# Retiming of the attention pipeline: preparation lead, pack, source and output-turn slots, and the start of routing

A Trainium2 kernel in raw Bass, reviewed for correctness before it was run.

## The reference

~~~python
import numpy as np
import jax
import jax.numpy as jnp
def _softmax(x, axis=-1):
    return jax.nn.softmax(x, axis=axis)
def _gelu(x):
    return jax.nn.gelu(x, approximate=True)
def _silu(x):
    return jax.nn.silu(x)
def _sigmoid(x):
    return jax.nn.sigmoid(x)
def _layernorm(x, axis=-1, eps=1e-05):
    m = jnp.mean(x, axis=axis, keepdims=True)
    v = jnp.var(x, axis=axis, keepdims=True)
    return (x - m) / jnp.sqrt(v + eps)
def _scatter_add(tgt, idx, src, axis=0):
    return tgt.at[idx].add(src)
def _segment_sum(src, seg, n):
    return jax.ops.segment_sum(src, seg, n)
kernel_name = 'mk_flamingo_gated_d1_seqx_r4_252ca5'
def setup_inputs(seed: int=0):
    np.random.seed(seed)
    _w = jnp.asarray
    def _rec_inputs():
        import jax
        import jax.numpy as jnp
        _rk = jax.random.key(seed)
        x = -0.0003929 + 0.9999 * jax.random.normal(jax.random.fold_in(_rk, 1), (16, 100, 512), jnp.float32)
        _lenS = 100 - jax.random.randint(jax.random.fold_in(_rk, 7), (16,), 0, max(1, 100 // 4) + 1, jnp.int32)
        _lenS2 = 361 - jax.random.randint(jax.random.fold_in(_rk, 8), (16,), 0, max(1, 361 // 4) + 1, jnp.int32)
        _ctx_2048P = jax.random.normal(jax.random.fold_in(_rk, 11), (16, 16, 512), jnp.float32)
        _ctx_2048c = jax.random.dirichlet(jax.random.fold_in(_rk, 511), 0.3 * jnp.ones((16,), jnp.float32), (16, 361))
        _ctx_2048t = jnp.einsum('bsk,bkd->bsd', _ctx_2048c, _ctx_2048P)
        _ctx_2048t = _ctx_2048t * jax.lax.rsqrt(jnp.mean(jnp.square(_ctx_2048t)) + 1e-12) * 0.953939
        ctx_2048 = -0.000514642 + 1.00011 * (_ctx_2048t + 0.3 * jax.random.normal(jax.random.fold_in(_rk, 611), (16, 361, 512), jnp.float32))
        _g = jax.random.normal(jax.random.fold_in(_rk, 9001), (2, 1), jnp.float32)
        _g = jnp.sign(_g) * jnp.maximum(jnp.abs(_g), 1.0) + (_g == 0) * 1.0
        g_xattn = _g[0]
        g_ffn = _g[1]
        return (x, ctx_2048, g_xattn, g_ffn)
    x, ctx_2048, g_xattn, g_ffn = _rec_inputs()
    def _L0_xattn_setup():
        import jax, jax.numpy as jnp
        import numpy as np
        DIM = 512
        NHEADS = 32
        HEAD_DIM = DIM // NHEADS
        EPS = 1e-06
        def _rmsnorm(t):
            return t * jax.lax.rsqrt(jnp.mean(t * t, axis=-1, keepdims=True) + EPS)
        key = jax.random.key(seed)
        kx, kc, kq, kk, kv = jax.random.split(key, 5)
        x = jax.random.normal(kx, (2, 1024, DIM), dtype=jnp.float32)
        context = jax.random.normal(kc, (2, 128, DIM), dtype=jnp.float32)
        std = 0.02
        Wq = jax.random.normal(kq, (DIM, DIM), dtype=jnp.float32) * std
        Wk = jax.random.normal(kk, (DIM, DIM), dtype=jnp.float32) * std
        Wv = jax.random.normal(kv, (DIM, DIM), dtype=jnp.float32) * std
        return {'x': x, 'context': context, 'Wq': Wq, 'Wk': Wk, 'Wv': Wv}
    _L0_xattn_all = _L0_xattn_setup()
    _L0_xattn_in = {k: v for k, v in _L0_xattn_all.items() if k in ('Wq', 'Wk', 'Wv')}
    del _L0_xattn_all
    def _L0_ffn_setup():
        import jax, jax.numpy as jnp
        import numpy as np
        B, S, D, F, E, K = (2, 512, 512, 1024, 8, 1)
        def _silu_mul(gu):
            g, u = jnp.split(gu, 2, axis=-1)
            return jax.nn.silu(g) * u
        def _moe_forward(hidden_states, router_w, w_gate_up, w_down, shared_gate_up, shared_down, top_k=K):
            b, s, d = hidden_states.shape
            x = hidden_states.reshape(-1, d)
            router_logits = x @ router_w.T
            topk_vals, topk_ids = jax.lax.top_k(router_logits, top_k)
            gate = jax.nn.sigmoid(topk_vals.astype(jnp.float32)).astype(x.dtype)
            xs = (x[:, None, :] * gate[:, :, None]).reshape(-1, d)
            ids_flat = topk_ids.reshape(-1)
            n_experts = w_gate_up.shape[0]
            def body(acc, inp):
                wg, wd, e = inp
                h = _silu_mul(xs @ wg)
                o = h @ wd
                mask = (ids_flat == e)[:, None]
                return (acc + jnp.where(mask, o, jnp.zeros((), o.dtype)), None)
            acc0 = jnp.zeros_like(xs)
            routed, _ = jax.lax.scan(body, acc0, (w_gate_up, w_down, jnp.arange(n_experts)))
            routed = routed.reshape(-1, top_k, d).sum(1)
            shared = _silu_mul(x @ shared_gate_up) @ shared_down
            return (routed + shared).reshape(b, s, d)
        key = jax.random.key(seed)
        ks = jax.random.split(key, 6)
        scale = 0.02
        return {'hidden_states': jax.random.normal(ks[0], (B, S, D), jnp.float32), 'router_w': jax.random.normal(ks[1], (E, D), jnp.float32) * scale, 'w_gate_up': jax.random.normal(ks[2], (E, D, 2 * F), jnp.float32) * scale, 'w_down': jax.random.normal(ks[3], (E, F, D), jnp.float32) * scale, 'shared_gate_up': jax.random.normal(ks[4], (D, 2 * F), jnp.float32) * scale, 'shared_down': jax.random.normal(ks[5], (F, D), jnp.float32) * scale}
    _L0_ffn_all = _L0_ffn_setup()
    _L0_ffn_in = {k: v for k, v in _L0_ffn_all.items() if k in ('router_w', 'w_gate_up', 'w_down', 'shared_gate_up', 'shared_down')}
    del _L0_ffn_all
    return {'x': x, 'ctx_2048': ctx_2048, 'g_xattn': g_xattn, 'g_ffn': g_ffn, 'L0_xattn_Wq': _L0_xattn_in['Wq'], 'L0_xattn_Wk': _L0_xattn_in['Wk'], 'L0_xattn_Wv': _L0_xattn_in['Wv'], 'L0_ffn_router_w': _L0_ffn_in['router_w'], 'L0_ffn_w_gate_up': _L0_ffn_in['w_gate_up'], 'L0_ffn_w_down': _L0_ffn_in['w_down'], 'L0_ffn_shared_gate_up': _L0_ffn_in['shared_gate_up'], 'L0_ffn_shared_down': _L0_ffn_in['shared_down']}
def reference(x, ctx_2048, g_xattn, g_ffn, L0_xattn_Wq, L0_xattn_Wk, L0_xattn_Wv, L0_ffn_router_w, L0_ffn_w_gate_up, L0_ffn_w_down, L0_ffn_shared_gate_up, L0_ffn_shared_down):
    import jax
    import jax.numpy as jnp
    def _L0_xattn_ref(x, context, Wq, Wk, Wv):
        import jax, jax.numpy as jnp
        import numpy as np
        DIM = 512
        NHEADS = 32
        HEAD_DIM = DIM // NHEADS
        EPS = 1e-06
        def _rmsnorm(t):
            return t * jax.lax.rsqrt(jnp.mean(t * t, axis=-1, keepdims=True) + EPS)
        b, n, _ = x.shape
        m = context.shape[1]
        q = x @ Wq.T
        k_raw = context @ Wk.T
        v_raw = context @ Wv.T
        q = q.reshape(b, n, NHEADS, HEAD_DIM).transpose(0, 2, 1, 3)
        kv = jnp.concatenate([k_raw, v_raw], axis=-1)
        kv = kv.reshape(b, m, NHEADS, HEAD_DIM, 2)
        k = kv[..., 0].transpose(0, 2, 1, 3)
        v = kv[..., 1].transpose(0, 2, 1, 3)
        q = _rmsnorm(q)
        k = _rmsnorm(k)
        scale = HEAD_DIM ** (-0.5)
        scores = jnp.einsum('bhnd,bhmd->bhnm', q, k) * scale
        attn = jax.nn.softmax(scores, axis=-1)
        out = jnp.einsum('bhnm,bhmd->bhnd', attn, v)
        return out.transpose(0, 2, 1, 3).reshape(b, n, NHEADS * HEAD_DIM)
    def _L0_ffn_ref(hidden_states, router_w, w_gate_up, w_down, shared_gate_up, shared_down):
        import jax, jax.numpy as jnp
        import numpy as np
        B, S, D, F, E, K = (2, 512, 512, 1024, 8, 1)
        def _silu_mul(gu):
            g, u = jnp.split(gu, 2, axis=-1)
            return jax.nn.silu(g) * u
        def _moe_forward(hidden_states, router_w, w_gate_up, w_down, shared_gate_up, shared_down, top_k=K):
            b, s, d = hidden_states.shape
            x = hidden_states.reshape(-1, d)
            router_logits = x @ router_w.T
            topk_vals, topk_ids = jax.lax.top_k(router_logits, top_k)
            gate = jax.nn.sigmoid(topk_vals.astype(jnp.float32)).astype(x.dtype)
            xs = (x[:, None, :] * gate[:, :, None]).reshape(-1, d)
            ids_flat = topk_ids.reshape(-1)
            n_experts = w_gate_up.shape[0]
            def body(acc, inp):
                wg, wd, e = inp
                h = _silu_mul(xs @ wg)
                o = h @ wd
                mask = (ids_flat == e)[:, None]
                return (acc + jnp.where(mask, o, jnp.zeros((), o.dtype)), None)
            acc0 = jnp.zeros_like(xs)
            routed, _ = jax.lax.scan(body, acc0, (w_gate_up, w_down, jnp.arange(n_experts)))
            routed = routed.reshape(-1, top_k, d).sum(1)
            shared = _silu_mul(x @ shared_gate_up) @ shared_down
            return (routed + shared).reshape(b, s, d)
        return _moe_forward(hidden_states, router_w, w_gate_up, w_down, shared_gate_up, shared_down)
    x = x + jnp.tanh(g_xattn[0]) * _L0_xattn_ref(_layernorm(x, axis=-1), ctx_2048, L0_xattn_Wq, L0_xattn_Wk, L0_xattn_Wv)
    x = x + jnp.tanh(g_ffn[0]) * _L0_ffn_ref(_layernorm(x, axis=-1), L0_ffn_router_w, L0_ffn_w_gate_up, L0_ffn_w_down, L0_ffn_shared_gate_up, L0_ffn_shared_down)
    return x
_drawn_inputs = setup_inputs
def setup_inputs(seed=0):
    import zlib
    import numpy as np
    out = dict(_drawn_inputs(seed))
    spreads = {}
    factors = {}
    for name, (base, spread) in spreads.items():
        noise = np.random.default_rng([zlib.crc32(name.encode()), seed]).standard_normal(out[name].shape)
        drawn = base * np.exp(spread * noise) if base else spread * noise
        out[name] = jnp.asarray(drawn.astype(out[name].dtype))
    for name, factor in factors.items():
        out[name] = (out[name] * factor).astype(out[name].dtype)
    return out
~~~

## The kernel before

This version passed the check below.

Parts that the change does not touch are left out, as marked.

~~~python
from contextlib import ExitStack
import concourse.bass as bass
from concourse import mybir
F32 = mybir.dt.float32
F32R = mybir.dt.float32r
F16 = mybir.dt.float16
I32 = mybir.dt.int32
U32 = mybir.dt.uint32
ALU = mybir.AluOpType
ACT = mybir.ActivationFunctionType
AX = mybir.AxisListType
MULT, ADD, SUB = ALU.mult, ALU.add, ALU.subtract
P = 128
LN_EPS = 1e-5
RMS_EPS = 1e-6
RSQRT_MAGIC = 0x5F3759DF
RSQRT_STEPS = 10
RMS_EVENTS = 1 + RSQRT_STEPS
HD = 16
GH = 4
HW = 2 * HD
LEAD = 18
PLACE = (0, 1, 3, 2)
TILE = (0, 1, 3, 2)
VALUE_AT = (0, 2, 5)
HEADS_AT = (1, 3, 6, 4)
PROJECTION_TILE = (0, 0, 1, 1, 3, 2, 2)
SRC_SLOTS = (-3, 0, 6, 13)
WEIGHT_SLOTS = (-7, 0, 1, 1, 12, 13)
RMS_SLOTS = (16, 19, 26)
RMS_TILES = (slice(0, 2), slice(3, 4), slice(2, 3))
RMS_OF = (0, 0, 2, 1)
PACK_SLOTS = (18, 19, 28, 21)
PACK_T_SLOTS = ((22,), (24,), (32,), (26, 27))
PACK_T_AT = (0, 1, 4, 2)
PV_SLOT = 3
OUT_SLOTS = (14, 28)
X_PARTS = ((0, 1), (1, 4), (4, 8), (8, 12), (12, 16))
X_SLOTS = (None, -14, 4, 28, 52)
ROUTE_SLOT = 364
X1_SLOT = 8
PAIR = ((0, 0), (0, 1), (1, 0))
CT = 4
FQ = 256
KF = FQ // P
NT = 2
TR = 112
SLOTS = NT * TR
ROUTE_V = 19
ROUTE_STEPS = 15
class Waits:
    def __init__(self, engine):
        self.engine, self.seen = engine, {}
    def wait_ge(self, sem, value):
        if value > self.seen.get(sem.name, 0):
            self.engine.wait_ge(sem, value)
            self.seen[sem.name] = value
class Kernel:
    pass
def carver(arena):
    offset = 0
    def carve(rows, shape, dt):
        nonlocal offset
        count = 1
        for n in shape:
            count *= n
        words = -(-count * mybir.dt.size(dt) // 4)
        view = arena[0:rows, offset:offset + words]
        offset += words
        assert offset <= arena.shape[1]
        if dt != arena.dtype:
            view = view.bitcast(dt)[:, 0:count]
        if len(shape) == 1:
            return view
        names = " ".join("abcd"[:len(shape)])
        return view.rearrange(f"p ({names}) -> p {names}", **dict(zip("abcd", shape)))
    return carve
def lay_out(k, nc, stack):
    def sem(name):
        return stack.enter_context(nc.semaphore(name))
    def sb(name, shape, dt, scope=stack):
        return scope.enter_context(nc.sbuf_tensor(name, shape, dt))
    k.bank = [stack.enter_context(nc.psum_tensor(f"bank{i}", [P, 512], F32)) for i in range(4)]
    k.score_banks = stack.enter_context(nc.psum_tensor("score_banks", [P, 4, 512], F32))
    k.bank += [k.score_banks[:, i, :] for i in range(4)]
    N, B, D, KD, H = k.N, k.B, k.D, k.KD, k.H
    k.ident32 = sb("ident32", [P, P], F32)
    k.ident16 = sb("ident16", [P, P], F16)
    k.gates = sb("gates", [P, 2], F32)
    k.x_all = sb("x_all", [N, B, D], F32)
    k.ln_raw = sb("ln_raw", [N, B, 6], F32)
    k.ln_mv = sb("ln_mv", [N, B, 2], F32)
    k.ln_var = sb("ln_var", [N, B], F32)
    k.ln_rstd = sb("ln_rstd", [N, B], F32)
    k.ln_tmp = sb("ln_tmp", [N, B], F32)
    arena_r = sb("arena_f32r", [P, 2 * 3 * KD * D + 2 * 2 * KD * P + 32], F32R)
    arena = sb("arena_f32", [P, 2 * KD * k.M + (1 + 1 + k.NMT + 1) * D], F32)
    carve_r, carve = carver(arena_r), carver(arena)
    scope = ExitStack()
    with scope:
        def buf(name, shape, dt):
            return sb(name, shape, dt, scope)
        k.wqT = [carve_r(P, [KD, D], F32R) for _ in range(2)]
        k.wkvT = [carve_r(P, [KD, 2, D], F32R) for _ in range(2)]
        k.ctx_raw = [carve(P, [KD, k.M], F32) for _ in range(2)]
        k.srcT = [[carve_r(P, [KD, P], F32R) for _ in range(2)] for _ in range(2)]
        k.xn = carve(N, [D], F32)
        k.square = carve(P, [D], F32)
        k.k_raw = carve(P, [k.NMT, D], F32)
        k.q_raw = carve(N, [D], F32)
        k.sumsq = [buf(f"sumsq{i}", [P, k.NMT + 1, H], F32) for i in range(2)]
        k.rms = [buf(f"rms{i}", [P, k.NMT + 1, H], F32) for i in range(2)]
        k.rms_tmp = buf("rms_tmp", [P, k.NMT + 1, H], F32)
        k.normed = [buf(f"normed{i}", [P, D], F32) for i in range(2)]
        k.k_pack = [buf(f"k_pack{t}", [P, H, HW], F16) for t in range(k.NMT)]
        k.q_pack = buf("q_pack", [N, 2, H, HW], F16)
        k.kT = [buf(f"kT{i}", [P, H // GH, k.NMT * P], F16) for i in range(2)]
        k.qT = [buf(f"qT{i}", [P, 2, H // GH, N], F16) for i in range(2)]
        k.w_stage = [buf(f"w_stage{i}", [P, KD, D], F32) for i in range(2)]
        k.values = [buf(f"values{i}", [P, k.NMT, H, HD + 1], F32) for i in range(3)]
        k.probs = [buf(f"probs{i}", [P, GH, GH, N], F32) for i in range(2)]
        k.outT = [buf(f"outT{i}", [P, 4, N], F32) for i in range(2)]
        k.heads_out = buf("heads_out", [N, H // 2, HD], F32)
        k.inv_sum = buf("inv_sum", [N, H], F32)
    E, CW, NCH, MS = k.E, k.CW, k.NCH, k.MAX_SWEEPS
    PART = KD * FQ
    carve_r, carve = carver(arena_r), carver(arena)
    def late(name, shape, dt):
        return sb(name, shape, dt)
    k.w_raw = [carve(P, [PART], F32) for _ in range(2)]
    k.w_split = [[[carve_r(P, [PART], F32R) for _ in range(2)] for _ in range(3)]]
    k.xnT = [[carve_r(P, [KD, CW], F32R) for _ in range(2)] for _ in range(2)]
    k.wrT = [carve_r(P, [KD, P], F32R) for _ in range(2)]
    k.rows = [carve(P, [D], F32) for _ in range(4)]
    k.logitsT = carve(E, [CW], F32)
    k.logits = carve(N, [CT, E], F32)
    k.top = carve(N, [CT, E], F32)
    k.top_index = carve(N, [CT, E], U32)
    k.expert = carve(N, [CT], F32)
    k.gate = carve(N, [CT], F32)
    k.gate_rstd = carve(N, [CT], F32)
    k.onehot = carve(N, [CT, E], F16)
    k.counted = carve(N, [2, E], F16)
    k.chunk_count = carve(N, [E], F32)
    k.place = carve(N, [CT, E], F32)
    k.slot_f = carve(N, [CT], F32)
    k.slot = carve(N, [B], I32)
    k.token_id = carve(N, [B], I32)
    k.columns = carve(N, [E], F32)
    k.list_base = carve(N, [E], F32)
    k.before = carve(N, [N], F16)
    k.ones16 = carve(N, [N], F16)
    k.sweep_edges = carve(1, [MS], F32)
    k.sweeps_f = carve(1, [2], F32)
    k.sweeps = carve(1, [1], I32)
    k.none_fill = carve(P, [E * k.CAP // P], I32)
    k.list_ids = carve(P, [E, NT], I32)
    k.w_raw += [late(f"w_raw{i}", [P, PART], F32) for i in range(2, 4)]
    k.xnT += [[late(f"xnT_{p}{c}", [P, KD, CW], F32R) for p in ("hi", "lo")] for c in range(2, NCH)]
    k.w_split += [[[late(f"w{n}{s}_{p}", [P, PART], F32R) for p in ("hi", "lo")]
                   for n in ("gate", "up", "down")] for s in range(1, 3)]
    k.hT = [[late("hT_hi0", [P, KF, CW], F32R), late("hT_lo0", [P, KF, CW], F32R)],
            [late("hT_hi1", [P, KF, CW], F32R), carve_r(P, [KF, CW], F32R)]]
    k.hidden = [carve(P, [CW], F32) for _ in range(2)]
    k.y_rows = [late(f"y_rows{i}", [P, D], F32) for i in range(NT)]
    lay_out_semaphores(k, sem)
def lay_out_semaphores(k, sem):
    k.x_in = [sem(f"x_in{i}") for i in range(len(X_PARTS))]
    k.ctx_in = [sem(f"ctx_in{i}") for i in ("_even", "_odd", "_rest")]
    k.weights_in = [sem(f"weights_in{i}") for i in range(4)]
    k.gates_in, k.router_in, k.lists_cleared, k.table_out, k.x2_out = (
        sem(n) for n in ("gates_in", "router_in", "lists_cleared", "table_out", "x2_out"))
    k.rows_out = [sem(f"rows_out{i}") for i in range(4)]
    k.gates_ready, k.ident32_made, k.ident16_made, k.constants_made = (
        sem(n) for n in ("gates_ready", "ident32_made", "ident16_made", "constants_made"))
    k.w_high, k.w_low = (sem(n) for n in ("w_high", "w_low"))
    k.ln_v, k.xn_made = (sem(n) for n in ("ln_v", "xn_made"))
    k.src_turned, k.src_high, k.src_low, k.projected = (
        sem(n) for n in ("src_turned", "src_high", "src_low", "projected"))
    k.v_copied, k.raw_copied, k.squared, k.summed = (
        sem(n) for n in ("v_copied", "raw_copied", "squared", "summed"))
    k.rms_v, k.scaled = (sem(n) for n in ("rms_v", "scaled"))
    k.pack_high, k.pack_low, k.pack_turned, k.kt_copied = (
        sem(n) for n in ("pack_high", "pack_low", "pack_turned", "kt_copied"))
    k.scored, k.exped, k.weighted, k.outs_cleared, k.outs_taken, k.out_turned, k.finish_v, k.x1_made = (
        sem(n) for n in ("scored", "exped", "weighted", "outs_cleared", "outs_taken", "out_turned",
                         "finish_v", "x1_made"))
    k.moe_constants, k.router_zero, k.router_turned, k.router_high, k.router_low = (
        sem(n) for n in ("moe_constants", "router_zero", "router_turned", "router_high", "router_low"))
    k.rt_normal, k.rt_turned, k.rt_high, k.rt_low, k.rt_small = (
        sem(n) for n in ("rt_normal", "rt_turned", "rt_high", "rt_low", "rt_small"))
    k.logits_made, k.logits_copied, k.logits_turned, k.gate_tanh, k.ranked, k.xs_made = (
        sem(n) for n in ("logits_made", "logits_copied", "logits_turned", "gate_tanh", "ranked", "xs_made"))
    k.counts_made, k.sweeps_v = (sem(n) for n in ("counts_made", "sweeps_v"))
    k.shared_down, k.x2_made, k.y_cleared = (sem(n) for n in ("shared_down", "x2_made", "y_cleared"))
    k.first = sweep_semaphores(sem, "first", it0=16, u0=4)
    k.again = sweep_semaphores(sem, "again", it0=0, u0=0)
class Sweep:
    pass
def sweep_semaphores(sem, name, it0, u0):
    r = Sweep()
    r.name, r.it0, r.u0 = name, it0, u0
    r.w_in = [sem(f"{name}_w_in{i}") for i in range(4)]
    r.w_high, r.w_low = sem(f"{name}_w_high"), sem(f"{name}_w_low")
    r.gu, r.silu, r.mult = sem(f"{name}_gu"), sem(f"{name}_silu"), sem(f"{name}_mult")
    r.h_high, r.h_low, r.routed_down = (sem(f"{name}_{n}") for n in ("h_high", "h_low", "routed_down"))
    r.ids_in = sem(f"{name}_ids_in")
    r.rows_in = [sem(f"{name}_rows_in{i}") for i in range(4)]
    r.xt_turned, r.xt_high, r.xt_low = (sem(f"{name}_{n}") for n in ("xt_turned", "xt_high", "xt_low"))
    r.residual_in = [sem(f"{name}_residual_in{i}") for i in range(NT)]
    r.y_added = sem(f"{name}_y_added")
    r.y_out = [sem(f"{name}_y_out{i}") for i in range(NT)]
    return r
def preparing(k, s):
    return [(b, s - prep_start(b)) for b in range(k.B) if -4 <= s - prep_start(b) < 40]
def prep_start(b):
    return 24 * (b - 2) + LEAD
def scoring(k, s):
    return [(b, s - 24 * b) for b in range(k.B) if 0 <= s - 24 * b < 40]
def unit_at(k, s):
    return (s // 24, s % 24 // 12, s % 12 // 4) if 0 <= s < 24 * k.B and s % 4 == 0 else None
def turn_order(k):
    order = []
    for s in range(k.first_slot, k.last_slot):
        for b, j in preparing(k, s):
            order += [("src", b)] if j == SRC_SLOTS[2] else []
            order += [("pack", b, t, half) for t in range(4) for half in range(len(PACK_T_SLOTS[t]))
                      if j == PACK_T_SLOTS[t][half]]
        for b, i in scoring(k, s):
            order += [("out", b, z) for z in range(2) if i == OUT_SLOTS[z]]
    return order, {name: n for n, name in enumerate(order)}
def projection_end(i):
    return (12 * i + 11) * 24 // 84
def taken_slot(i):
    return projection_end(i) + 1
def pe_attention(k):
    PE, w = k.PE, Waits(k.PE)
    for s in range(k.first_slot, k.last_slot):
        if unit_at(k, s + 1):
            pe_scores(k, PE, w, s + 1)
        for b, j in preparing(k, s):
            if j == SRC_SLOTS[2]:
                pe_turn_source(k, PE, w, b)
            for n in range(84):
                if n * 24 // 84 == j:
                    pe_project(k, PE, w, b, n)
            for t in range(4):
                for half in range(len(PACK_T_SLOTS[t])):
                    if j == PACK_T_SLOTS[t][half]:
                        pe_turn_pack(k, PE, w, b, t, half)
        for b, i in scoring(k, s):
            for z in range(2):
                if i == OUT_SLOTS[z]:
                    pe_turn_outputs(k, PE, w, b, z)
            for u in range(6):
                if i == 4 * u + PV_SLOT:
                    pe_weighted_values(k, PE, w, b, u // 3, u % 3)
        if s == ROUTE_SLOT - 1:
            pe_turn_router(k, PE, w)
        if 0 <= s - ROUTE_SLOT < ROUTE_STEPS:
            pe_route(k, PE, w, 0, s - ROUTE_SLOT)
    return w
def wait_turn_bank(k, w, name):
    place = k.turn_place[name]
    if place:
        kind, *at = k.turn_names[place - 1]
        if kind == "src":
            w.wait_ge(k.src_low, 4 * at[0] + 3)
        elif kind == "out":
            w.wait_ge(k.finish_v, 4 * at[0] + 2 * at[1] + 2)
        else:
            w.wait_ge(k.kt_copied, 5 * at[0] + PACK_T_AT[at[1]] + at[2] + 1)
def pe_turn_source(k, PE, w, b):
    w.wait_ge(k.ident32_made, 2)
    w.wait_ge(k.xn_made, b + 1)
    wait_turn_bank(k, w, ("src", b))
    bank = k.bank[0]
    for j in range(k.KD):
        turned = PE.transpose(bank[:, P * j:P * j + k.N], k.xn[:, P * j:P * j + P], k.ident32[0:k.N, 0:k.N])
    turned.then_inc(k.src_turned, 1)
def pe_project(k, PE, w, b, n):
    i, m = divmod(n, 12)
    t = PROJECTION_TILE[i]
    rows, j, (a, c) = k.rows_of(t), m // 3, PAIR[m % 3]
    place = 7 * b + i
    bank = k.bank[2 + (place + 1) % 2]
    kind = 2 if t == k.NMT else 0 if i in VALUE_AT else 1
    weight = k.wqT[c][:, j] if kind == 2 else k.wkvT[c][:, j, 1 - kind, :]
    w.wait_ge(k.w_low, 2 * kind + j // 2 + 1)
    if m == 0:
        w.wait_ge(k.src_low, 4 * b + PLACE[t] + 1)
        if place >= 2:
            b_, i_ = divmod(place - 2, 7)
            if i_ in VALUE_AT:
                w.wait_ge(k.v_copied, 3 * b_ + VALUE_AT.index(i_) + 1)
            else:
                w.wait_ge(k.squared, 4 * b_ + PLACE[HEADS_AT.index(i_)] + 1)
    product = PE.matmul(bank[0:rows, :], k.srcT[PLACE[t] % 2][a][:, j, 0:rows], weight, start=(m == 0), stop=(m == 11))
    if m == 11:
        product.then_inc(k.projected, 1)
def pe_turn_pack(k, PE, w, b, t, half):
    w.wait_ge(k.ident16_made, 1)
    rows, pack = (P, k.k_pack[t]) if t < k.NMT else (k.N, k.q_pack)
    w.wait_ge(k.pack_low, 4 * b + PLACE[t] + 1)
    wait_turn_bank(k, w, ("pack", b, t, half))
    blocks = k.H // GH
    heads = (pack[:] if t < k.NMT else pack[:, half]).rearrange("p (a g) c -> p a (g c)", g=GH)
    for a in range(blocks):
        turned = PE.transpose(turned_pack(k)[:, a, 0:rows], heads[0:rows, a, :], k.ident16[0:rows, 0:rows])
    turned.then_inc(k.pack_turned, 1)
def turned_pack(k):
    return k.bank[0][:].bitcast(F16).rearrange("p (a r) -> p a r", a=k.H // GH)
def pe_scores(k, PE, w, s):
    b, z, t = unit_at(k, s)
    n = s // 4
    w.wait_ge(k.kt_copied, 5 * b + (5 if t == k.NMT - 1 else 4))
    w.wait_ge(k.exped, n)
    for r in range(GH):
        block = GH * z + r
        for part in range(2):
            for j in range(GH):
                rows = slice(HW * j, HW * j + HW)
                product = PE.matmul(k.score_banks[:, j, k.N * r:k.N * r + k.N],
                                    k.kT[b % 2][rows, block, P * t:P * t + P], k.qT[b % 2][rows, part, block, :],
                                    start=(part == 0), stop=(part == 1))
    product.then_inc(k.scored, 1)
def pe_weighted_values(k, PE, w, b, z, t):
    n = 6 * b + 3 * z + t
    m = k.rows_of(t)
    w.wait_ge(k.outs_cleared, 1)
    w.wait_ge(k.v_copied, 3 * b + t + 1)
    w.wait_ge(k.exped, n + 1)
    w.wait_ge(k.outs_taken, 2 * b + z)
    for r in range(GH):
        for j in range(GH):
            product = PE.matmul(k.bank[1][HW * j:HW * j + HD + 1, k.N * r:k.N * r + k.N],
                                k.values[b % 3][0:m, t, 16 * z + GH * r + j, :], k.probs[n % 2][0:m, j, r, :],
                                start=(t == 0 and r == 0), stop=(t == k.NMT - 1 and r == GH - 1),
                                skip_group_check=True)
    product.then_inc(k.weighted, 1)
def pe_turn_outputs(k, PE, w, b, z):
    w.wait_ge(k.outs_taken, 2 * b + z + 1)
    wait_turn_bank(k, w, ("out", b, z))
    bank = k.bank[0]
    for j in range(4):
        turned = PE.transpose(bank[0:k.N, P * j:P * j + P], k.outT[z][:, j, :], k.ident32[:])
    turned.then_inc(k.out_turned, 1)
def act_attention(k):
    A, w = k.A, Waits(k.A)
    for i, g in enumerate((k.g_xattn, k.g_ffn)):
        A.dma_start(k.gates[:, i:i + 1], g.rearrange("(a n) -> a n", a=1).to_broadcast([P, 1])).then_inc(k.gates_in, 16)
    for s in range(k.first_slot, k.last_slot):
        for n in (n for n, at in enumerate(WEIGHT_SLOTS) if prep_start(0) + at == s):
            act_weight_high(k, A, w, n)
        if s == -13:
            w.wait_ge(k.constants_made, k.n_constants)
        if unit_at(k, s):
            act_exp(k, A, w, s)
        if s == -13:
            w.wait_ge(k.gates_in, 32)
            A.activation(k.gates[:], k.gates[:], ACT.Tanh).then_inc(k.gates_ready, 1)
        for b, j in preparing(k, s):
            for p in range(4):
                if j == SRC_SLOTS[p] + 1:
                    act_source_high(k, A, w, b, TILE[p])
            for n in range(7):
                if j == taken_slot(n):
                    if n in VALUE_AT:
# ... lines 369 to 371 left out
            for t in range(4):
                if j == PACK_SLOTS[t] + 1:
                    act_pack_high(k, A, w, b, t)
                for half in range(len(PACK_T_SLOTS[t])):
                    if j == PACK_T_SLOTS[t][half] + 1:
                        act_copy_pack(k, A, w, b, t, half)
        for b, i in scoring(k, s):
            for z in range(2):
                if i == 12 * z + 8 + PV_SLOT + 1:
                    act_take_outputs(k, A, w, b, z)
        if s == ROUTE_SLOT - 1:
            act_router_high(k, A, w)
        if 0 <= s - ROUTE_SLOT < ROUTE_STEPS:
            act_route(k, A, w, 0, s - ROUTE_SLOT)
        if 0 <= s - ROUTE_SLOT - ROUTE_STEPS < 2:
            act_part_high(k, k.first, A, w, s - ROUTE_SLOT - ROUTE_STEPS)
    return w
def weight_views(k, n):
    kind, half = divmod(n, 2)
    j = slice(2 * half, 2 * half + 2)
    split = [t[:, j, :] for t in k.wqT] if kind == 2 else [t[:, j, 1 - kind, :] for t in k.wkvT]
    return k.w_stage[kind % 2][:, j, :], *split
def act_weight_high(k, A, w, n):
    src, high, _ = weight_views(k, n)
    w.wait_ge(k.weights_in[n % 4], 16 * (n // 4 + 1))
    A.activation(high, src, ACT.Copy).then_inc(k.w_high, 1)
def source_views(k, b, t):
    rows = k.rows_of(t)
    if t < k.NMT:
        src = k.ctx_raw[b % 2][:, :, P * t:P * t + rows]
    else:
        src = k.bank[0][:].rearrange("p (k r) -> p k r", k=k.KD)[:, :, 0:rows]
    return src, *(s[:, :, 0:rows] for s in k.srcT[PLACE[t] % 2])
def act_source_high(k, A, w, b, t):
    src, high, _ = source_views(k, b, t)
    n = 4 * b + PLACE[t]
    if t < k.NMT:
        w.wait_ge(k.ctx_in[b % 2], 16 * (b // 2 + 1))
        w.wait_ge(k.ctx_in[2], 16 if b or t else 0)
    else:
        w.wait_ge(k.src_turned, b + 1)
    if n >= 2:
        w.wait_ge(k.projected, 7 * ((n - 2) // 4) + HEADS_AT[TILE[(n - 2) % 4]] + 1)
    A.activation(high, src, ACT.Copy).then_inc(k.src_high, 1)
def projection_bank(k, b, i):
    return k.bank[2 + (7 * b + i + 1) % 2]
def act_take_heads(k, A, w, b, t):
    i = HEADS_AT[t]
    rows = k.rows_of(t)
    dst = k.k_raw[0:rows, t, :] if t < k.NMT else k.q_raw
    psum = projection_bank(k, b, i)[0:rows, :]
    n = 4 * b + PLACE[t]
    w.wait_ge(k.projected, 7 * b + i + 1)
    w.wait_ge(k.scaled, n - 3)
    A.activation(dst, psum, ACT.Copy).then_inc(k.raw_copied, 1)
    w.wait_ge(k.summed, n)
    A.activation(k.square[0:rows, :], psum, ACT.Square).then_inc(k.squared, 1)
def act_copy_values(k, A, w, b, t):
    m = k.rows_of(t)
    psum = projection_bank(k, b, VALUE_AT[t])[0:m, :].rearrange("p (h d) -> p h d", d=HD)
    w.wait_ge(k.projected, 7 * b + VALUE_AT[t] + 1)
    w.wait_ge(k.weighted, 6 * (b - 2))
    A.activation(k.values[b % 3][0:m, t, :, 0:HD], psum, ACT.Copy).then_inc(k.v_copied, 1)
def pack_views(k, t):
    if t < k.NMT:
        pack = k.k_pack[t]
        return k.rows_of(t), k.k_raw[:, t, :], pack[:].unsqueeze(2)[:, :, :, 0:HD], pack[:, :, HD:HW]
    pack = k.q_pack[:, 0].rearrange("p h (s d) -> p h s d", s=2)
    return k.N, k.q_raw, pack, k.q_pack[:, 1, :, 0:HD]
def normed_view(k, t):
    return k.normed[PLACE[t] % 2][0:k.rows_of(t), :].rearrange("p (h d) -> p h d", d=HD)
def act_pack_high(k, A, w, b, t):
    rows, _, high, _ = pack_views(k, t)
    w.wait_ge(k.scaled, 4 * b + PLACE[t] + 1)
    w.wait_ge(k.pack_turned, 5 * (b - 1) + PACK_T_AT[t] + len(PACK_T_SLOTS[t]))
    src = normed_view(k, t).unsqueeze(2)
    A.activation(high[0:rows], src if t < k.NMT else src.to_broadcast([rows, k.H, 2, HD]), ACT.Copy).then_inc(k.pack_high, 1)
def act_copy_pack(k, A, w, b, t, half):
    psum = turned_pack(k)
    w.wait_ge(k.pack_turned, 5 * b + PACK_T_AT[t] + half + 1)
    w.wait_ge(k.scored, 6 * (b - 1))
    if t < k.NMT:
        dst = k.kT[b % 2][:, :, P * t:P * t + P]
    else:
        dst, psum = k.qT[b % 2][:, half], psum[:, :, 0:k.N]
    A.activation(dst.bitcast(F32), psum.bitcast(F32), ACT.Copy).then_inc(k.kt_copied, 1)
def act_exp(k, A, w, s):
    n = s // 4
    w.wait_ge(k.scored, n + 1)
    w.wait_ge(k.weighted, n - 1)
    A.activation(k.probs[n % 2][:], k.score_banks[:, :, 0:GH * k.N].rearrange("p j (r n) -> p j r n", r=GH),
                 ACT.Exp, scale=float(HD) ** -0.5).then_inc(k.exped, 1)
def act_take_outputs(k, A, w, b, z):
    w.wait_ge(k.weighted, 6 * b + 3 * z + 3)
    w.wait_ge(k.out_turned, 2 * b + z - 1)
    A.activation(k.outT[z][:], k.bank[1][:, 0:4 * k.N].rearrange("p (r n) -> p r n", r=4), ACT.Copy).then_inc(k.outs_taken, 1)
def dve_attention(k):
    V, w = k.V, Waits(k.V)
    V.memset(k.bank[1][:, 0:GH * k.N], 0.0).then_inc(k.outs_cleared, 1)
    for s in range(k.first_slot, k.last_slot):
        for n in (n for n, at in enumerate(WEIGHT_SLOTS) if prep_start(0) + at == s):
            dve_weight_low(k, V, w, n)
        if s == prep_start(0) + 2:
            w.wait_ge(k.constants_made, 2)
            w.wait_ge(k.ident32_made, 2)
            V.tensor_copy(k.ident16[:], k.ident32[:]).then_inc(k.ident16_made, 1)
        if s == -13:
            w.wait_ge(k.constants_made, k.n_constants)
        for c in range(len(X_PARTS)):
            if c:
                dve_layer_norm(k, V, w, 0, c, s - X_SLOTS[c])
            elif s == k.first_slot:
                for step in range(CT + 2):
                    dve_layer_norm(k, V, w, 0, 0, step)
        for b, j in preparing(k, s):
            for p in range(4):
                if j == SRC_SLOTS[p] + 2:
                    dve_source_low(k, V, w, b, TILE[p])
            if j == SRC_SLOTS[2] - 2:
                dve_normalise_x(k, V, w, b)
            for n in range(7):
                if j == taken_slot(n) + 1 and n not in VALUE_AT:
                    dve_sum_squares(k, V, w, b, PROJECTION_TILE[n])
            for g in range(3):
                if j == RMS_SLOTS[g]:
                    dve_rms(k, V, w, b, g)
            for t in range(4):
                if j == PACK_SLOTS[t]:
                    dve_scale(k, V, w, b, t)
        for b, i in scoring(k, s):
            for z in range(2):
                dve_finish(k, V, w, b, z, i - OUT_SLOTS[z] - 1)
        for c in range(4):
            dve_layer_norm(k, V, w, 1, c, s - 96 * (c + 1) - X1_SLOT)
        if s == ROUTE_SLOT - 2:
            dve_router_zero(k, V, w)
        if s == ROUTE_SLOT - 1:
            dve_router_low(k, V, w)
        if 0 <= s - ROUTE_SLOT < ROUTE_STEPS:
            dve_route(k, V, w, 0, s - ROUTE_SLOT)
        if 0 <= s - ROUTE_SLOT - ROUTE_STEPS < 2:
            dve_part_low(k, k.first, V, w, s - ROUTE_SLOT - ROUTE_STEPS)
    return w
def rsqrt_step(engine, y, t, x, i):
    if i == 0:
        return engine.tensor_scalar(y.bitcast(I32), x.bitcast(I32), -0.5, float(RSQRT_MAGIC), MULT, ADD)
    if i % 3 == 1:
        return engine.scalar_tensor_tensor(out=t, in0=y, scalar=-0.5, in1=y, op0=MULT, op1=MULT)
    if i % 3 == 2:
        return engine.tensor_tensor(t, t, x, MULT)
    return engine.scalar_tensor_tensor(out=y, in0=t, scalar=1.5, in1=y, op0=ADD, op1=MULT)
def dve_weight_low(k, V, w, n):
    src, high, low = weight_views(k, n)
    w.wait_ge(k.w_high, n + 1)
    V.tensor_tensor(low, src, high.bitcast(F32), SUB).then_inc(k.w_low, 1)
def ln_part(x1, c):
    return (CT * c, CT * c + CT) if x1 else X_PARTS[c]
def ln_done(x1, c):
    done = 0
    for at in [(0, i) for i in range(len(X_PARTS))] + [(1, i) for i in range(4)]:
        first, end = ln_part(*at)
        done += 2 * (end - first) + 1 + RSQRT_STEPS
        if at == (x1, c):
            return done
def dve_layer_norm(k, V, w, x1, c, step):
    first, end = ln_part(x1, c)
    before = ln_done(x1, c) - 1 - RSQRT_STEPS
    if 0 <= step < end - first:
        if x1:
            w.wait_ge(k.x1_made, 2 * end)
        else:
            w.wait_ge(k.x_in[c], 16)
        V.bn_stats(k.ln_raw[:, first + step, :], k.x_all[:, first + step, :]).then_inc(k.ln_v, 1)
    part = slice(first, end)
    if step == CT:
        w.wait_ge(k.ln_v, before - (end - first))
        for b in range(first, end):
            V.bn_aggr(k.ln_mv[:, b, :], k.ln_raw[:, b, :]).then_inc(k.ln_v, 1)
        w.wait_ge(k.ln_v, before)
        V.tensor_scalar(k.ln_var[:, part], k.ln_mv[:, part, 1], LN_EPS, None, ADD).then_inc(k.ln_v, 1)
    if step == CT + 1:
        for i in range(RSQRT_STEPS):
            w.wait_ge(k.ln_v, before + 1 + i)
            rsqrt_step(V, k.ln_rstd[:, part], k.ln_tmp[:, part], k.ln_var[:, part], i).then_inc(k.ln_v, 1)
def dve_source_low(k, V, w, b, t):
    src, high, low = source_views(k, b, t)
    w.wait_ge(k.src_high, 4 * b + PLACE[t] + 1)
    V.tensor_tensor(low, src, high.bitcast(F32), SUB).then_inc(k.src_low, 1)
def dve_normalise_x(k, V, w, b):
    w.wait_ge(k.ln_v, ln_done(0, [c for c, (first, end) in enumerate(X_PARTS) if first <= b < end][0]))
    w.wait_ge(k.src_turned, b)
    V.tensor_scalar(k.xn, k.x_all[:, b, :], k.ln_mv[:, b, 0:1], k.ln_rstd[:, b:b + 1], SUB, MULT).then_inc(k.xn_made, 1)
def dve_sum_squares(k, V, w, b, t):
    rows = k.rows_of(t)
    w.wait_ge(k.squared, 4 * b + PLACE[t] + 1)
    if b >= 2:
        w.wait_ge(k.rms_v, 3 * RMS_EVENTS * (b - 1))
    V.tensor_reduce(k.sumsq[b % 2][0:rows, t, :], k.square[0:rows, :].rearrange("p (h d) -> p h d", d=HD),
                    AX.X, ADD).then_inc(k.summed, 1)
def dve_rms(k, V, w, b, g):
    tiles = RMS_TILES[g]
    s, root, tmp = (t[:, tiles, :] for t in (k.sumsq[b % 2], k.rms[b % 2], k.rms_tmp))
    before = RMS_EVENTS * (3 * b + g)
    w.wait_ge(k.summed, 4 * b + 2 + g)
    V.tensor_scalar(s, s, 1.0 / HD, RMS_EPS, MULT, ADD).then_inc(k.rms_v, 1)
    w.wait_ge(k.scaled, 4 * (b - 2) + 2 + g)
    for step in range(RSQRT_STEPS):
        w.wait_ge(k.rms_v, before + step + 1)
        rsqrt_step(V, root, tmp, s, step).then_inc(k.rms_v, 1)
def dve_scale(k, V, w, b, t):
    rows, src, _, _ = pack_views(k, t)
    n = 4 * b + PLACE[t]
    w.wait_ge(k.rms_v, RMS_EVENTS * (3 * b + RMS_OF[t] + 1))
    w.wait_ge(k.raw_copied, n + 1)
    w.wait_ge(k.pack_low, n - 1)
    V.tensor_tensor(normed_view(k, t), src[0:rows].rearrange("p (h d) -> p h d", d=HD),
                    k.rms[b % 2][0:rows, t, :].unsqueeze(2).to_broadcast([rows, k.H, HD]), MULT).then_inc(k.scaled, 1)
def pack_low(k, engine, t):
    rows, _, high, low = pack_views(k, t)
    return engine.tensor_tensor(low[0:rows], normed_view(k, t), high[0:rows, :, 0, :], SUB)
def dve_finish(k, V, w, b, z, step):
    n = 2 * b + z
    heads = slice(16 * z, 16 * z + 16)
    turned = k.bank[0][0:k.N, :].rearrange("n (h c) -> n h c", c=32)
    o = k.heads_out[:]
    xb = k.x_all[:, b, :].rearrange("p (h d) -> p h d", d=HD)[:, heads, :]
    if step == 0:
        w.wait_ge(k.out_turned, n + 1)
        V.reciprocal(k.inv_sum[:, heads], turned[:, :, HD]).then_inc(k.finish_v, 1)
        w.wait_ge(k.finish_v, 2 * n + 1)
        w.wait_ge(k.x1_made, n)
        V.tensor_tensor(o, turned[:, :, 0:HD], k.inv_sum[:, heads].unsqueeze(2).to_broadcast([k.N, 16, HD]),
                        MULT).then_inc(k.finish_v, 1)
    if step == 1:
        w.wait_ge(k.gates_ready, 1)
        w.wait_ge(k.finish_v, 2 * n + 2)
        V.scalar_tensor_tensor(out=xb, in0=o, scalar=k.gates[0:k.N, 0:1], in1=xb, op0=MULT, op1=ADD).then_inc(k.x1_made, 1)
def pool_attention(k):
    G, w = k.G, Waits(k.G)
    G.memset(k.ident32[:], 0.0).then_inc(k.ident32_made, 1)
    w.wait_ge(k.ident32_made, 1)
    G.affine_select(out=k.ident32[:], in_=k.ident32[:], compare_op=ALU.not_equal, fill=1.0, base=0,
                    pattern=[[-1, P]], channel_multiplier=1).then_inc(k.ident32_made, 1)
    for t in k.sumsq:
        G.memset(t[:], 1.0).then_inc(k.constants_made, 1)
    for t in k.values:
        G.memset(t[:, :, :, HD:HD + 1], 1.0).then_inc(k.constants_made, 1)
    w.wait_ge(k.src_low, 2)
    for t in k.k_pack + [k.q_pack]:
        G.memset(t[:].bitcast(F32), 0.0).then_inc(k.constants_made, 1)
    for s in range(k.first_slot, k.last_slot):
        for b, j in preparing(k, s):
            for t in range(4):
                if j == PACK_SLOTS[t] + 2:
                    w.wait_ge(k.pack_high, 4 * b + PLACE[t] + 1)
                    pack_low(k, G, t).then_inc(k.pack_low, 1)
        if s == ROUTE_SLOT - 3:
            pool_moe_constants(k, G, w)
        if 0 <= s - ROUTE_SLOT < ROUTE_STEPS:
            pool_route(k, G, w, 0, s - ROUTE_SLOT)
    return w
def route_bank(k, place):
# ... lines 634 to 1206 left out
def build_program(nc, x, ctxT, g_xattn, g_ffn, w_q, w_k, w_v, w_router, w_gate_up, w_down,
# ... lines 1208 to 1225 left out
    k.gated_rows = nc.dram_tensor("gated_rows", (k.T, k.D), F32).ap()
    k.x2_rows = nc.dram_tensor("x2_rows", (k.T, k.D), F32).ap()
    k.out_rows = out.rearrange("b n d -> (b n) d")
    k.lists = nc.dram_tensor("expert_lists", (k.E * k.CAP, 1), I32).ap()
# ... lines 1230 to 1292 left out
_INS = ["x", "ctx_2048", "g_xattn", "g_ffn", "L0_xattn_Wq", "L0_xattn_Wk", "L0_xattn_Wv",
        "L0_ffn_router_w", "L0_ffn_w_gate_up", "L0_ffn_w_down", "L0_ffn_shared_gate_up",
        "L0_ffn_shared_down"]
def kernel(**inputs):
# ... lines 1297 to 1307 left out
    for name in _INS:
        arrays[name] = np.ascontiguousarray(laid_out.get(name, inputs[name]))
        args.append(nc.dram_tensor(name, arrays[name].shape, mybir.dt.from_np(arrays[name].dtype),
                                   kind="ExternalInput").ap())
    out = nc.dram_tensor("out", arrays["x"].shape, F32, kind="ExternalOutput").ap()
# ... lines 1313 to 1316 left out
~~~

## The change

The change re-spaces the software pipeline of the attention phase so that the users of PSUM bank 0 (source turn, pack turns, output turns) fall about three slots apart instead of bunching up. Preparation of each batch starts three slots earlier (`LEAD = 15`). The last key tile's pack moves later, and the output turns of all batches but the last move to slots 30 and 33 through `out_slots`. The second layer norm and `ROUTE_SLOT` are shifted to match, so that routing starts three slots sooner.

~~~diff
--- before.py
+++ after.py
@@ -18,28 +18,26 @@
 RMS_EVENTS = 1 + RSQRT_STEPS
 HD = 16
 GH = 4
 HW = 2 * HD
-LEAD = 18
+LEAD = 15
 PLACE = (0, 1, 3, 2)
 TILE = (0, 1, 3, 2)
 VALUE_AT = (0, 2, 5)
 HEADS_AT = (1, 3, 6, 4)
 PROJECTION_TILE = (0, 0, 1, 1, 3, 2, 2)
-SRC_SLOTS = (-3, 0, 6, 13)
+SRC_SLOTS = (-3, 0, 9, 13)
 WEIGHT_SLOTS = (-7, 0, 1, 1, 12, 13)
-RMS_SLOTS = (16, 19, 26)
+RMS_SLOTS = (16, 19, 27)
 RMS_TILES = (slice(0, 2), slice(3, 4), slice(2, 3))
 RMS_OF = (0, 0, 2, 1)
-PACK_SLOTS = (18, 19, 28, 21)
-PACK_T_SLOTS = ((22,), (24,), (32,), (26, 27))
+PACK_SLOTS = (18, 20, 31, 22)
+PACK_T_SLOTS = ((21,), (24,), (36,), (27, 30))
 PACK_T_AT = (0, 1, 4, 2)
 PV_SLOT = 3
-OUT_SLOTS = (14, 28)
 X_PARTS = ((0, 1), (1, 4), (4, 8), (8, 12), (12, 16))
 X_SLOTS = (None, -14, 4, 28, 52)
-ROUTE_SLOT = 364
-X1_SLOT = 8
+ROUTE_SLOT = 361
 PAIR = ((0, 0), (0, 1), (1, 0))
 CT = 4
 FQ = 256
 KF = FQ // P
@@ -214,8 +212,10 @@
 def preparing(k, s):
     return [(b, s - prep_start(b)) for b in range(k.B) if -4 <= s - prep_start(b) < 40]
 def prep_start(b):
     return 24 * (b - 2) + LEAD
+def out_slots(k, b):
+    return (30, 33) if b + 1 < k.B else (14, 27)
 def scoring(k, s):
     return [(b, s - 24 * b) for b in range(k.B) if 0 <= s - 24 * b < 40]
 def unit_at(k, s):
     return (s // 24, s % 24 // 12, s % 12 // 4) if 0 <= s < 24 * k.B and s % 4 == 0 else None
@@ -226,9 +226,9 @@
             order += [("src", b)] if j == SRC_SLOTS[2] else []
             order += [("pack", b, t, half) for t in range(4) for half in range(len(PACK_T_SLOTS[t]))
                       if j == PACK_T_SLOTS[t][half]]
         for b, i in scoring(k, s):
-            order += [("out", b, z) for z in range(2) if i == OUT_SLOTS[z]]
+            order += [("out", b, z) for z in range(2) if i == out_slots(k, b)[z]]
     return order, {name: n for n, name in enumerate(order)}
 def projection_end(i):
     return (12 * i + 11) * 24 // 84
 def taken_slot(i):
@@ -249,9 +249,9 @@
                     if j == PACK_T_SLOTS[t][half]:
                         pe_turn_pack(k, PE, w, b, t, half)
         for b, i in scoring(k, s):
             for z in range(2):
-                if i == OUT_SLOTS[z]:
+                if i == out_slots(k, b)[z]:
                     pe_turn_outputs(k, PE, w, b, z)
             for u in range(6):
                 if i == 4 * u + PV_SLOT:
                     pe_weighted_values(k, PE, w, b, u // 3, u % 3)
@@ -499,11 +499,11 @@
                 if j == PACK_SLOTS[t]:
                     dve_scale(k, V, w, b, t)
         for b, i in scoring(k, s):
             for z in range(2):
-                dve_finish(k, V, w, b, z, i - OUT_SLOTS[z] - 1)
+                dve_finish(k, V, w, b, z, i - out_slots(k, b)[z] - 1)
         for c in range(4):
-            dve_layer_norm(k, V, w, 1, c, s - 96 * (c + 1) - X1_SLOT)
+            dve_layer_norm(k, V, w, 1, c, s - 96 * (c + 1) - (12 if c < 3 else 6))
         if s == ROUTE_SLOT - 2:
             dve_router_zero(k, V, w)
         if s == ROUTE_SLOT - 1:
             dve_router_low(k, V, w)
~~~

## The check

The check is the build for the chip, then a run in the instruction-level simulator with its race detector on. The run must end, and the outputs must be finite and agree with the reference within bounds. The ways it can end:

A. it passes
B. a data race: two accesses to the same memory (SBUF, PSUM or DRAM) that nothing orders, a PSUM bank conflict among them
C. a semaphore race: a wait that different increments can meet, or an increment or clear that is not ordered with a wait and can change what the wait sees
D. deadlock or hang: instructions wait on each other for ever, whether the build finds the cycle, the simulator stops, or the run times out
E. NaN or inf turns up in an output or on the way
F. wrong values: finite, but they differ from the reference by more than the check allows
G. a read of memory that was never written or still holds another tile's data, or an access out of bounds
H. the build refuses the kernel: no space, an operand or instruction that the hardware rules do not allow, or a check of the builder such as low-precision accumulation
I. the chip stops the program with an error

## The review, before the run

Slots are per-engine program order, so the question is which waits still stand between the moved instructions.

**Bank 0.** Modulo 24, the users are now:
- source turn at 0
- pack t2 of the earlier batch at 3
- outputs at 6 and 9
- packs t0, t1 and t3 at 12, 15, 18 and 21

`turn_order` and `pe_attention` visit them in the same order, both through `out_slots`, and `wait_turn_bank` waits for the previous reader. For b=15 the outputs fall at s=374 and 387, which is alone. Safe.

**Counts.**
- Pack order stays t0, t1, t3, t2 (18, 20, 22, 31), so `scaled`, `pack_high` and `pack_low` still follow `PLACE`.
- `kt_copied` for batch b ends at s=24b+4, before b+1 starts at 24b+13. `pe_scores` needs 5b+4 at slot 24b-1, and the second q half is copied at 24b-2. The t2 copy at 24b+4 precedes its score at 24b+7. Safe.

**Sources.** The turn is at j=9, high at 10, low at 11, and projection i=4 starts at j=13. `srcT` reuse waits on `projected` from j=6 and j=13. `xn` is made at j=7. Safe.

**RMS.** Sums of squares land at j=8, 15, 18 and 25, before the RMS groups at 16, 19 and 27. `k_raw` reuse waits on `scaled`. Safe.

**Outputs and x1.** `outT[z]` is retaken at 24b+36 and 24b+48, after its turns at 24b+30 and 24b+33. For b=3 the last `x1_made` is at s=107 and the layer norm starts at 108. For b=15 they are at 389 and 390. Safe.

**Constants at start-up.** Pool zeroes the packs: `for t in k.k_pack + [k.q_pack]: G.memset(t[:].bitcast(F32), 0.0).then_inc(k.constants_made, 1)`. ACT later writes the high halves into the same bytes in `act_pack_high`. The only ACT wait on `constants_made` itself is `if s == -13: w.wait_ge(k.constants_made, k.n_constants)`, an absolute slot that the change leaves alone.
- Before: `prep_start(0)` = -48+18 = -30. `act_pack_high` for b=0, t=0 runs at j=19, s=-11, after the wait.
- After: `prep_start(0)` = -33. The same call runs at s=-14, one slot before the wait.

Its own waits do not help. `scaled >= 1` comes from DVE, and the `pack_turned` bound is 5·(-1)+0+1, which is negative and emits nothing.

DVE issues that scale at s=-15, also before its own `s == -13` wait. From Pool it has seen only `constants_made >= 2` (the two `sumsq` memsets) and `ident32_made >= 2`. The pack memsets come after those, behind Pool's `src_low >= 2`. `dve_scale` asks `pack_low >= -1`, which is no wait. PE has seen only `ident32_made` from Pool by then, and it turns the first pack at s=-12.

No chain therefore leads from the memset of `k_pack[0]` to ACT's write of it. Pool probably finishes long before in time, so values would likely be right, but a race detector that follows semaphores should see two unordered writes. Tiles 1, 3 and 2 of b=0 run at s=-12, -10 and -1, after the wait.

`sumsq` is covered by the DVE wait at `prep_start(0) + 2`, which is relative. The ones columns of `values` reach PE through `exped`, after the ACT wait. Both are safe.

**Routing hand-over.** `pool_moe_constants` runs at `ROUTE_SLOT - 3` = 358. The last `pack_low` of b=15 is now at 327+33 = 360, where it used to precede the constants (360 against 361). The MoE small buffers share arena words with `k_raw`. Unless that function waits on `scaled` itself, it has lost an implied ordering with the t2 scale. A wait there on the final pack turn would instead deadlock. Its body is not shown.

`first_slot` is also not shown. It must follow `LEAD`, since weight 0 is due at -40.

**Least trust:** the fixed `s == -13` wait against `act_pack_high` at s=-14.

Chances: A 9%, B 77%, C 2%, D 7%, E 1%, F 2%, G 1%, H 1%, I 0%.

Forecast: B

## The result

The version failed with a data race.

~~~text
RaceCondition: Single-core race (core 0)
WRITE(k_pack0) without proper synchronization with prior op WRITE(k_pack0) which is Pool instruction #13, but this WRITE is only synchronized with Pool instructions through #9.
Prior Instruction I-321 :  PL Memset wait:S[src_low]>=2 out=[dt.float32@k_pack0_set:[[512, 128], [1, 512]]] mode=Const constant=0  update:S[constants_made]++1
Current Instruction I-791 : ACT Activation wait:S[scaled]>=1 out=[dt.float16@k_pack0_set:[[1024, 128], [32, 32], [1, 16]]] in=[dt.float32@normed0_set:[[512, 128], [1, 512]], 0, 1, 0] func=ActivationFunctionType.Copy  update:S[pack_high]++1
~~~

## The repair

A later version passed the same check. Against the failing version:

~~~diff
--- before.py
+++ after.py
@@ -346,23 +346,23 @@
         turned = PE.transpose(bank[0:k.N, P * j:P * j + P], k.outT[z][:, j, :], k.ident32[:])
     turned.then_inc(k.out_turned, 1)
 def act_attention(k):
     A, w = k.A, Waits(k.A)
     for i, g in enumerate((k.g_xattn, k.g_ffn)):
         A.dma_start(k.gates[:, i:i + 1], g.rearrange("(a n) -> a n", a=1).to_broadcast([P, 1])).then_inc(k.gates_in, 16)
     for s in range(k.first_slot, k.last_slot):
         for n in (n for n, at in enumerate(WEIGHT_SLOTS) if prep_start(0) + at == s):
             act_weight_high(k, A, w, n)
-        if s == -13:
+        if s == prep_start(0) + 16:
             w.wait_ge(k.constants_made, k.n_constants)
         if unit_at(k, s):
             act_exp(k, A, w, s)
-        if s == -13:
+        if s == prep_start(0) + 16:
             w.wait_ge(k.gates_in, 32)
             A.activation(k.gates[:], k.gates[:], ACT.Tanh).then_inc(k.gates_ready, 1)
         for b, j in preparing(k, s):
             for p in range(4):
                 if j == SRC_SLOTS[p] + 1:
                     act_source_high(k, A, w, b, TILE[p])
             for n in range(7):
                 if j == taken_slot(n):
                     if n in VALUE_AT:
@@ -469,19 +469,19 @@
     V, w = k.V, Waits(k.V)
     V.memset(k.bank[1][:, 0:GH * k.N], 0.0).then_inc(k.outs_cleared, 1)
     for s in range(k.first_slot, k.last_slot):
         for n in (n for n, at in enumerate(WEIGHT_SLOTS) if prep_start(0) + at == s):
             dve_weight_low(k, V, w, n)
         if s == prep_start(0) + 2:
             w.wait_ge(k.constants_made, 2)
             w.wait_ge(k.ident32_made, 2)
             V.tensor_copy(k.ident16[:], k.ident32[:]).then_inc(k.ident16_made, 1)
-        if s == -13:
+        if s == prep_start(0) + 16:
             w.wait_ge(k.constants_made, k.n_constants)
         for c in range(len(X_PARTS)):
             if c:
                 dve_layer_norm(k, V, w, 0, c, s - X_SLOTS[c])
             elif s == k.first_slot:
                 for step in range(CT + 2):
                     dve_layer_norm(k, V, w, 0, 0, step)
         for b, j in preparing(k, s):
             for p in range(4):
~~~

## Which parts matter

Each of these was run through the same check:

- only the part of the repair at lines 355 to 355 (from `if s == -13:`) of the failing version: passed the check
- only the part of the repair at lines 359 to 359 (from `if s == -13:`) of the failing version: failed with a data race, as before
- only the part of the repair at lines 478 to 478 (from `if s == -13:`) of the failing version: passed the check

## Why

**The fault.** `pool_attention` zeroes the pack buffers with `G.memset(t[:].bitcast(F32), 0.0).then_inc(k.constants_made, 1)`. Later `act_pack_high` writes the high halves into the same bytes. ACT and DVE each had one wait for all constants, and both sat at a fixed slot: `if s == -13:` followed by `w.wait_ge(k.constants_made, k.n_constants)`. The work behind those waits is placed relative to `prep_start(0)`, which moves with `LEAD`.

With `LEAD = 18`, `prep_start(0)` is -48 + 18 = -30. `PACK_SLOTS[0]` is 18, so DVE scales tile 0 of batch 0 at s = -12. ACT writes `k_pack[0]` one slot later, at -11. Both come after -13.

With `LEAD = 15`, `prep_start(0)` is -33. The scale falls at s = -15 and the ACT write at s = -14, both ahead of -13 in their engines' programs.

**How the message comes about.** `act_pack_high` waits for `scaled` to reach 1. Its `pack_turned` bound is 5·(-1) + 0 + 1 = -4, which emits no wait. So ACT knows of Pool only what other engines pass on.

DVE's wait that reaches furthest into Pool's program at that point is `w.wait_ge(k.constants_made, 2)`, issued at `prep_start(0) + 2`. That value is reached by the two `sumsq` memsets. In Pool order, the second `sumsq` memset is followed by three `values` memsets and then `k_pack[0]`. The pack memset is therefore four instructions after the second `sumsq` memset.

The tool shows waits folded into the instructions, and it names #9 and #13, also four apart. So #9 is the second `sumsq` memset and #13 the `k_pack[0]` memset. No semaphore chain leads from #13 to ACT's write, I-791.

**The repair.** It replaces the three fixed tests by `if s == prep_start(0) + 16:`, which is s = -17. The runs of parts decide which matter:

- Line 355 alone, ACT's wait, passes. ACT then waits for every constant before its write at -14.
- Line 478 alone, DVE's wait, passes. DVE then waits before the scale at -15, and ACT inherits that through `scaled`.
- Line 359 alone fails as before. It only moves the `gates_in` wait and the gate `Tanh` earlier.

Either wait is enough, and either is a cure: it adds the missing order between the memset and the write. Writing the slot relative to `prep_start(0)` also lets it follow `LEAD`. The earlier wait closes no cycle, because in the code shown Pool's pack memsets wait on other engines only for `src_low >= 2`, and DVE gives the second increment at s = -31.

The pack, source and output slots, `out_slots` and `ROUTE_SLOT = 361` are unchanged in the passing version. They raise no fault of their own in this check.

**Not settled.** The definition of `n_constants` is left out above. That it counts all nine constant memsets (two, three and four) is an inference. The passing runs need it only to reach the `k_pack[1]` memset, the seventh, because the later packs of batch 0 are also ordered through `pack_low`.

## On a chip

Harm is possible but unlikely: the overview page of the Trainium skill says engines run independently and that unsynchronised access to the same memory is a real hazard, so a late memset could zero part of `k_pack[0]` after ACT filled it. In the code, the ACT write follows projections, squares, sums and ten rsqrt steps that come after the `src_low` value Pool waits for, so the memset would normally have ended long before. No chip run is shown.

## The review in hindsight

The forecast was right, and so was the cause. The step that decided it was putting the moved and unmoved slots on one axis: "The same call runs at s=-14, one slot before the wait." It then closed the indirect routes, noting that DVE had seen only `constants_made >= 2` and that the `pack_turned` bound is negative. That is what the tool's #9 against #13 says.

There is one small flaw. The review says PE "has seen only `ident32_made` from Pool by then". PE also waits for `src_low >= 2`, and DVE increments that after its own wait for two constants. PE therefore also inherits Pool's order through the second `sumsq` memset. That still stops short of the pack memset, so the conclusion stands.

The worry over `pool_moe_constants` running before the last `pack_low` depended on a body that is left out. The passing version keeps those slots and raised nothing in this check.

## What to carry to other kernels

When a change shifts the start of a software pipeline, list every slot test written as a literal number and recompute what now falls before it. A wait that guards work placed relative to a base should be placed relative to the same base. For a buffer cleared by one engine and filled by another, follow the actual semaphore values from clear to fill. A fill that probably comes later in time is still unordered if the only inherited value counts earlier clears.
